# A change to a kernel

A Trainium2 kernel in raw Bass. Each change is traced through the code before it is run; then its result is given, and at the end why.

## The inputs

From the reference program:

~~~python
kernel_name = 'mk_gnn_resnorm_d2_gnn_r32_2594b8'
~~~

The reference program's inputs, by name, type and shape:

~~~text
x: float32 [3125, 16]
src: int32 [103125]
dst: int32 [103125]
edge_attr_13: float32 [103125, 13]
L0_gnn_W1: float32 [16, 16]
L0_gnn_b1: float32 [16]
L0_gnn_W2: float32 [16, 16]
L0_gnn_b2: float32 [16]
L1_gnn_fnet_w1: float32 [13, 32]
L1_gnn_fnet_b1: float32 [32]
L1_gnn_fnet_w2: float32 [32, 256]
L1_gnn_fnet_b2: float32 [256]
L1_gnn_gru_w_ih: float32 [48, 16]
L1_gnn_gru_w_hh: float32 [48, 16]
L1_gnn_gru_b_ih: float32 [48]
L1_gnn_gru_b_hh: float32 [48]
~~~

## The kernel

This version passes the check below. Parts that the changes do not touch are left out, as marked.

~~~python
import concourse.bass as bass
from concourse import mybir
from contextlib import ExitStack
NODES, FEAT, EDGES, EDGE_FEAT, HIDDEN = 3125, 16, 103125, 13, 32
P = 125
NT = NODES // P
# ... lines 7 to 26 stand in the diff
    with ctx:
        def sb(name, shape, dt=f32):
            return ctx.enter_context(nc.sbuf_tensor(name, shape, dt))
# ... lines 30 to 38 stand in the diff
        first_f = sb("first_f", [CH + 1, CHUNKS])
        ident = sb("ident", [P, P])
# ... lines 41 to 75 stand in the diff
        inv_deg = sb("inv_deg", [P, NT, 1])
# ... lines 77 to 79 left out
        flag_f = sb("flag_f", [1, 1])
# ... lines 81 to 93 stand in the diff
        dst_ready = sem("dst_ready")
        bases_ready = sem("bases_ready")
        flags_sum = sem("flags_sum")
        flag_ready = sem("flag_ready")
        v_step = sem("v_step")
        onehot_ready = sem("onehot_ready")
# ... lines 100 to 109 stand in the diff
        placed = sem("placed")
        added = sem("added")
        mlp_done = sem("mlp_done")
        hidden_ready = sem("hidden_ready")
# ... lines 114 to 116 left out
        g_hidden_copied = sem("g_hidden_copied")
        g_transposed = sem("g_transposed")
        g_hidden_ready = sem("g_hidden_ready")
        g_weights = sem("g_weights")
        g_prod_ready = sem("g_prod_ready")
        g_msg_ready = sem("g_msg_ready")
# ... lines 123 to 125 left out
        table_ready = sem("table_ready")
# ... lines 127 to 136 left out
        sqrt_in = sem("sqrt_in")
# ... lines 138 to 167 stand in the diff
                      (bih[:, :], bih_in.to_broadcast([P, GATES])), (bhh[:, :], bhh_in.to_broadcast([P, GATES]))]
# ... lines 169 to 183 stand in the diff
            sp.wait_ge(out_stored, 16)
        @block.gpsimd
        def _(pool):
            pool.wait_ge(flag_ready, 1)
            general = pool.value_load(flag_i[0:1, 0:1], min_val=0, max_val=1)
# ... lines 189 to 204 stand in the diff
                        pool.wait_ge(g_idx_ready, t + (1 + (ph - 1) * TILES))
                        pool.sem_inc(gather_turn, 1)
                        pool.indirect_dma_start(
                            out=g_x[:, :], out_offset=None, in_=tables[ph],
                            in_offset=bass.IndirectOffsetOnAxis(ap=g_idx[:, 0:1], axis=0)
                        ).then_inc(g_gathered[ph], 16)
                pool.nop()
# ... lines 212 to 235 stand in the diff
                if ph == GRU1:
                    act.wait_ge(hidden_ready, CHUNKS)
                if ph > DEG:
                    act.wait_ge(table_turned, ph)
                    for b in range(7):
                        w = min(4, NT - 4 * b) * P
# ... lines 242 to 254 stand in the diff
                with act.Else():
                    if ph == GCN1:
                        steps(act, relu_hidden)
# ... lines 258 to 264 stand in the diff
                    nc.scalar.activation(gate_i[:, :, 0:32], gate_i[:, :, 0:32], ACT.Sigmoid).then_inc(rz_out, 1)
# ... lines 266 to 271 left out
        def _(dve):
            chained = [0]
            def link(ins):
                chained[0] += 1
                ins.then_inc(v_step, 1)
                dve.wait_ge(v_step, chained[0])
# ... lines 278 to 289 stand in the diff
            from_chunk = hidden[:, TILES:2 * TILES]
            for n0, n1, b in ((0, half, 0), (half, TILES, 1)):
# ... lines 292 to 294 left out
                last = nc.vector.tensor_tensor(from_chunk[:, n0:n1].rearrange("p (c j) -> p c j", j=CH),
# ... lines 296 to 311 left out
            link(nc.vector.tensor_scalar(flag_f[:, :], bank[3][0:1, 0:1], 0.5, None, ALU.is_ge))
# ... lines 313 to 339 stand in the diff
                link(nc.vector.tensor_reduce(stat[:, :, :], y[:, :, :], AX.X, ALU.add))
# ... lines 341 to 344 left out
                nc.vector.tensor_scalar(var[:, :, :], var[:, :, :], 1.0 / FEAT, 1e-5, ALU.mult, ALU.add).then_inc(sqrt_in, 1)
                dve.wait_ge(sqrt_out, turn)
                link(nc.vector.reciprocal(var[:, :, :], var[:, :, :]))
                return nc.vector.tensor_tensor(to, y[:, :, :], var[:, :, :].to_broadcast([P, NT, FEAT]), ALU.mult)
# ... lines 349 to 376 stand in the diff
                        dve.wait_ge(mlp_done, CHUNKS)
                    with dve.Fori(0, TILES) as t:
                        if ph > DEG:
                            dve.wait_ge(g_blocks, t + (1 + ph * TILES))
# ... lines 381 to 387 stand in the diff
                                                           dst_f[:, ds(t, 1)], ALU.add, ALU.is_equal)
                        last.then_inc(g_wide_ready, 1)
                        if ph > DEG:
# ... lines 391 to 401 stand in the diff
                            part = acc[:, b * BLK:(b + 1) * BLK]
                            last = nc.vector.tensor_tensor(part, part, bank[b][0:FEAT, 0:BLK], ALU.add)
                        last.then_inc(g_added, 1)
                    dve.wait_ge(g_added, 1 + (ph + 1) * TILES)
                dve.nop().then_inc(node_free, 1)
                dve.wait_ge(node_sums, ph + 1)
                if ph == DEG:
                    count = bank[7][0:P, 0:NT * FEAT].rearrange("p (t f) -> p t f", f=FEAT)[:, :, 0:1]
                    nc.vector.tensor_scalar(stat[:, :, :], count, 1.0, None, ALU.max)
                    nc.vector.tensor_scalar(var[:, :, :], count, 1.0, None, ALU.add).then_inc(sqrt_in, 1)
                    dve.wait_ge(sqrt_out, 1)
                    link(nc.vector.reciprocal(dinv[:, :, :], var[:, :, :]))
                    link(nc.vector.reciprocal(inv_deg[:, :, :], stat[:, :, :]))
# ... lines 415 to 420 stand in the diff
                    link(nc.vector.tensor_tensor(y[:, :, :], y[:, :, :], gb[ph - GCN1][:, :].rearrange("p (o f) -> p o f", o=1)
                                                 .to_broadcast([P, NT, FEAT]), ALU.add))
                    dve.wait_ge(table_stored, 16 * ph)
                    dve.wait_ge(table_turned, ph)
                    if ph == GCN1:
                        link(nc.vector.tensor_scalar(y[:, :, :], y[:, :, :], 0.0, None, ALU.max))
                        nc.vector.tensor_tensor(table[:, :, :], y[:, :, :], dinv[:, :, :].to_broadcast([P, NT, FEAT]),
                                                ALU.mult).then_inc(table_ready, 1)
                    else:
# ... lines 430 to 435 stand in the diff
                    def bias(ap, w):
                        return ap.rearrange("p (o g) -> p o g", o=1).to_broadcast([P, NT, w])
                    for b in range(3):
# ... lines 439 to 442 left out
                        last = nc.vector.tensor_tensor(gate_h[:, t0:t1, :], bank[3 + b][0:P, 0:w].rearrange("p (t g) -> p t g", g=GATES),
# ... lines 444 to 446 left out
                    nc.vector.tensor_tensor(gate_i[:, :, 0:32], gate_i[:, :, 0:32], gate_h[:, :, 0:32], ALU.add).then_inc(rz_in, 1)
                    dve.wait_ge(rz_out, ph - GRU1 + 1)
                    link(nc.vector.tensor_tensor(gate_n[:, :, 0:16], gate_i[:, :, 0:16], gate_h[:, :, 32:48], ALU.mult))
                    nc.vector.tensor_tensor(gate_n[:, :, 0:16], gate_n[:, :, 0:16], gate_i[:, :, 32:48], ALU.add).then_inc(n_in, 1)
# ... lines 451 to 454 left out
                    if ph == GRU1:
# ... lines 456 to 461 stand in the diff
                        nc.vector.tensor_copy(y[:, :, :], z[:, :, :]).then_inc(out_ready, 1)
        @block.tensor
        def _(pe):
            mm = nc.tensor.matmul
            pe.wait_ge(dst_ready, 1)
            pe.wait_ge(consts_in, 16 * (N_CONSTS + 1))
# ... lines 468 to 470 left out
            mm(bank[2][0:SLOTS, 0:CHUNKS], slot_matrix[:, :], first_f[:, :], start=True, stop=True).then_inc(bases_ready, 1)
            pe.wait_ge(flags_sum, 1)
            mm(bank[3][0:1, 0:1], stat[:, 0, :], ones[:, 0:1], start=True, stop=True).then_inc(flags_sum, 1)
# ... lines 474 to 495 stand in the diff
                for j in range(CH):
                    if ph >= GRU1:
                        win = xwin[s][:, j * 128:(j + 1) * 128].rearrange("p (n i) -> p n i", i=FEAT)
                        for q in range(4):
# ... lines 500 to 511 stand in the diff
                    part = sums_sb[s][:, :].rearrange("p (m r) -> p r m", r=4)
                    for r in range(4):
                        mm(to, part[:, r, :], w2q[:, r, :], start=(r == 0), stop=False)
                    mm(to, xsum_sb[s][:, :], b2m[:, :], start=False, stop=True).then_inc(slotted, 1)
                else:
                    mm(to, xsum_sb[s][:, :], ident[0:FEAT, 0:FEAT], start=True, stop=True).then_inc(slotted, 1)
# ... lines 518 to 534 stand in the diff
                    for t in range(NT):
                        last = mm(bank[t // 4][0:FEAT, (t % 4) * P:(t % 4 + 1) * P], table[:, t, :], ident[:, :],
                                  start=True, stop=True)
# ... lines 538 to 571 stand in the diff
                        what = ones[:, 0:FEAT] if ph == DEG else g_x[:, :] if ph <= GCN2 else g_msg[:, :]
                        pe.wait_ge(g_wide_ready, t + (1 + ph * TILES))
                        pe.wait_ge(g_added, t + (1 + ph * TILES))
                        for b in range(BLOCKS):
                            last = mm(bank[b][0:FEAT, 0:BLK], what, wide[:, b * BLK:(b + 1) * BLK], start=True, stop=True)
                        last.then_inc(g_blocks, 1)
                pe.nop()
                pe.wait_ge(node_free, ph + 1)
                if ph == DEG:
                    for t in range(NT):
                        last = mm(bank[7][0:P, t * FEAT:(t + 1) * FEAT], acc_view(t), ident[0:FEAT, 0:FEAT], start=True, stop=True)
                    last.then_inc(node_sums, 1)
                elif ph <= GCN2:
# ... lines 585 to 597 stand in the diff
    import concourse.bacc as bacc
    from concourse.bass_utils import run_bass_kernel_spmd
    def flat(name, shape):
        return np.ascontiguousarray(np.asarray(inputs[name]).reshape(shape))
    def turned(name, shape):
        return np.ascontiguousarray(np.asarray(inputs[name]).reshape(shape).T)
    slot_matrix = np.concatenate([np.kron(np.eye(CH), np.ones((1, WIN))), np.tile(np.arange(WIN), (1, CH))])
# ... lines 605 to 611 stand in the diff
        "gw1": flat("L0_gnn_W1", (FEAT, FEAT)), "gb1": flat("L0_gnn_b1", (1, FEAT)),
# ... lines 613 to 617 left out
        "iota": np.tile(np.arange(BLK, dtype=np.float32), (P, 1)),
# ... lines 619 to 627 left out
~~~

## The check

Each version is built for the chip and then run in the instruction-level simulator with its race detector on. The run must end, and the outputs must be finite and agree with the reference within bounds. A version can fail by a data race, a semaphore race, a deadlock, NaN or inf, wrong values, a read of memory that it has not written, or a refusal by the build. The simulator fills memory that was never written with NaN and refuses most reads of bytes that still belong to an earlier tile.

## Change 1, to the kernel above

~~~diff
--- before.py
+++ after.py
@@ -7,20 +7,25 @@
 TILES = EDGES // P
 CH = 11
 CHUNKS = TILES // CH
+POOL_T = 5
+PE_T = CH - POOL_T
+KEYS = 5
+EC = PE_T * P
 WIN = 8
 SLOTS = CH * WIN
 SPAN = 64
 BLK = 456
 BLOCKS = 7
 ACCW = BLK * BLOCKS
+BASE, TURN = 32, 64
 GATES = 3 * FEAT
 CW = CH * HIDDEN
 XW = CH * WIN * FEAT
-PAIRS = 34
+QUADS = 17
 DEG, GCN1, GCN2, GRU1, GRU2 = range(5)
-def gnn_kernel(nc, x_in, src_in, dst_in, first_in, edge_t, w1_in, b1_in, gw1_in, gb1_in, gw2_in, gb2_in,
+def gnn_kernel(nc, x_in, src_in, src_flat, keys_in, dst_in, first_in, edge_t, w1_in, b1_in, gw1_in, gb1_in, gw2_in, gb2_in,
                w2_in, b2_in, wih_t, whh_t, bih_in, bhh_in, ident_in, iota_in, slot_in, out):
-    f32, i32 = mybir.dt.float32, mybir.dt.int32
+    f32, i32, bf16, f16 = mybir.dt.float32, mybir.dt.int32, mybir.dt.bfloat16, mybir.dt.float16
     ALU, ACT, AX = mybir.AluOpType, mybir.ActivationFunctionType, mybir.AxisListType
     ds = bass.ds
     ctx = ExitStack()
@@ -30,9 +35,8 @@
         def sem(name):
             return ctx.enter_context(nc.semaphore(name))
         src_i = sb("src_i", [P, TILES], i32)
-        dst_i = sb("dst_i", [P, TILES], i32)
         dst_f = sb("dst_f", [P, TILES])
-        onehot = sb("onehot", [P, TILES, WIN])
+        onehot = sb("onehot", [P, TILES, WIN], bf16)
         hidden = sb("hidden", [P, TILES * HIDDEN])
         slot_node = sb("slot_node", [SLOTS, CHUNKS])
         first_i = sb("first_i", [CH, CHUNKS], i32)
@@ -41,35 +45,49 @@
         iota = sb("iota", [P, BLK])
         slot_matrix = sb("slot_matrix", [CH + 1, SLOTS])
         ones = sb("ones", [P, P])
+        ones_half = sb("ones_half", [P, FEAT], bf16)
         w1b1 = sb("w1b1", [EDGE_FEAT + 1, HIDDEN])
         w2q = sb("w2q", [128, 4, FEAT])
         b2m = sb("b2m", [FEAT, FEAT])
         w2row = sb("w2row", [HIDDEN, FEAT * FEAT])
-        b2row = sb("b2row", [1, FEAT * FEAT])
         gw = [sb("gw1", [FEAT, FEAT]), sb("gw2", [FEAT, FEAT])]
         gb = [sb("gb1", [P, FEAT]), sb("gb2", [P, FEAT])]
         wih = sb("wih", [FEAT, GATES])
-        whh = sb("whh", [FEAT, GATES])
+        whh = sb("whh", [TURN + FEAT, GATES])[TURN:TURN + FEAT, :]
+        gw_self = [sb(f"gw_self{k}", [TURN + FEAT, FEAT])[TURN:TURN + FEAT, :] for k in range(2)]
         bih = sb("bih", [P, GATES])
         bhh = sb("bhh", [P, GATES])
-        idx = [sb(f"idx{s}", [P, CH], i32) for s in range(2)]
-        xsrc = [sb(f"xsrc{s}", [P, CH, FEAT]) for s in range(2)]
+        keys = sb("keys", [P, KEYS])
+        low_hot = sb("low_hot", [P, TILES, KEYS], bf16)
+        idx = [sb(f"idx{s}", [P, POOL_T], i32) for s in range(4)]
+        xsrc = [sb(f"xsrc{s}", [P, CH, FEAT]) for s in range(4)]
+        key_row = [sb(f"key_row{s}", [P, EC], f16) for s in range(4)]
+        key_hot = [sb(f"key_hot{s}", [P, KEYS, EC], bf16) for s in range(2)]
+        window = [sb(f"window{s}", [P, SLOTS]) for s in range(2)]
         hidden_ring = [sb(f"hidden_ring{s}", [P, CW]) for s in range(2)]
         sums_sb = [sb(f"sums_sb{s}", [128, CW]) for s in range(2)]
         xsum_sb = [sb(f"xsum_sb{s}", [FEAT, SLOTS]) for s in range(2)]
         slots_sb = [sb(f"slots_sb{s}", [SLOTS, FEAT]) for s in range(2)]
         place = [sb(f"place{s}", [SLOTS, SPAN]) for s in range(2)]
+        dst_i = hidden[:, 6 * TILES:7 * TILES].bitcast(i32)
+        low_f, key_f, key_p = (hidden[:, k * TILES:(k + 1) * TILES] for k in (2, 3, 4))
+        key_f16 = hidden[:, 5 * TILES:6 * TILES].bitcast(f16)[:, 0:TILES]
         scratch = sb("scratch", [P, 3 * NT * GATES])
         edges_sb = [scratch[0:EDGE_FEAT + 1, s * CH * P:(s + 1) * CH * P] for s in range(2)]
         xwin = [scratch[:, s * XW:(s + 1) * XW] for s in range(2)]
         wide = scratch[:, 0:ACCW]
         gate_i, gate_h, gate_n = (scratch[:, k * NT * GATES:(k + 1) * NT * GATES]
                                   .rearrange("p (t g) -> p t g", g=GATES) for k in range(3))
-        acc = sb("acc", [FEAT, ACCW])
-        table_t = sb("table_t", [FEAT, NODES])
+        rows = sb("rows", [TURN + FEAT, ACCW])
+        acc = rows[0:FEAT, :]
+        table_t = rows[TURN:TURN + FEAT, 0:NODES]
+        first_dst = rows[BASE:BASE + 1, 0:TILES].bitcast(i32)
+        b2row = rows[BASE:BASE + 1, TILES:TILES + FEAT * FEAT]
         x0 = sb("x0", [P, NT, FEAT])
         x1 = sb("x1", [P, NT, FEAT])
         table = sb("table", [P, NT, FEAT])
+        parts = sb("parts", [P, 3, NT, FEAT], bf16)
+        picked = sb("picked", [P, PE_T, KEYS, FEAT])
         y = sb("y", [P, NT, FEAT])
         z = sb("z", [P, NT, FEAT])
         dinv = sb("dinv", [P, NT, 1])
@@ -81,13 +99,15 @@
         flag_i = sb("flag_i", [1, 1], i32)
         g_idx = sb("g_idx", [P, 1], i32)
         g_x = sb("g_x", [P, FEAT])
-        g_hidden = sb("g_hidden", [P, HIDDEN])
-        g_hidden_t = sb("g_hidden_t", [HIDDEN, P])
-        g_prod = sb("g_prod", [P, FEAT, FEAT])
+        g_hidden = hidden_ring[1][:, 0:HIDDEN]
+        g_hidden_t = hidden_ring[0][0:HIDDEN, 0:P]
+        g_prod = picked[:, :, :, :].rearrange("p j b f -> p (j b) f")[:, 0:FEAT, :]
         g_msg = sb("g_msg", [P, FEAT])
         bank = [ctx.enter_context(nc.psum_tensor(f"bank{i}", [128, 512], f32)) for i in range(8)]
-        sum_bank, slot_bank, place_bank, mlp_bank = bank[0:2], bank[2:4], bank[4:6], bank[6:8]
+        sum_bank, slot_bank, place_bank, pick_bank, mlp_bank = bank[0:2], bank[2:4], bank[4:6], bank[6], bank[7]
         tables = [None] + [nc.dram_tensor(f"table_dram{k}", [NODES, FEAT], f32).ap() for k in range(1, 5)]
+        keys_dram = nc.dram_tensor("keys_dram", [P, TILES], f16).ap()
+        keys_flat = keys_dram.rearrange("(o p) t -> o (p t)", o=1)
         ints_in = sem("ints_in")
         consts_in = sem("consts_in")
         edges_in = [sem(f"edges_in{s}") for s in range(2)]
@@ -100,10 +120,19 @@
         acc_zero = sem("acc_zero")
         idx_ready = sem("idx_ready")
         gather_turn = sem("gather_turn")
-        gathered = [None] + [[sem(f"gathered{k}_{s}") for s in range(2)] for k in range(1, 5)]
+        gathered = [None] + [[sem(f"gathered{k}_{s}") for s in range(4)] for k in range(1, 5)]
+        keys_made = sem("keys_made")
+        keys_stored = sem("keys_stored")
+        key_row_in = [sem(f"key_row_in{s}") for s in range(4)]
+        key_hot_ready = sem("key_hot_ready")
+        parts_ready = sem("parts_ready")
+        pick_done = sem("pick_done")
+        picked_low = sem("picked_low")
+        xsrc_ready = sem("xsrc_ready")
         xwin_ready = sem("xwin_ready")
         place_ready = sem("place_ready")
         summed = sem("summed")
+        window_copied = sem("window_copied")
         xsum_copied = sem("xsum_copied")
         slotted = sem("slotted")
         slots_copied = sem("slots_copied")
@@ -138,30 +167,38 @@
         sqrt_out = sem("sqrt_out")
         out_ready = sem("out_ready")
         out_stored = sem("out_stored")
-        N_CONSTS = 20
+        N_CONSTS = 23
+        SLOT_USES = [len(range(r, CHUNKS, 4)) for r in range(4)]
         ROOTS = (DEG, GCN2, GRU2)
         def steps(eng, step):
-            for c in range(5):
-                step(c, c % 2)
-            with eng.Fori(0, PAIRS) as i:
-                step(i * 2 + 5, 1)
-                step(i * 2 + 6, 0)
-            for c in (73, 74):
-                step(c, c % 2)
+            for c in range(4):
+                step(c, c % 2, c % 4, c // 4 + 1)
+            with eng.Fori(0, QUADS) as i:
+                for k in range(4, 8):
+                    step(i * 4 + k, k % 2, k % 4, i + (k // 4 + 1))
+            for c in (72, 73, 74):
+                step(c, c % 2, c % 4, c // 4 + 1)
+        def later(c, n):
+            return not isinstance(c, int) or c >= n
+        def within(c, ahead):
+            return not isinstance(c, int) or c + ahead < CHUNKS
         def acc_view(t):
             return acc[:, 0:NODES].rearrange("f (p t) -> f t p", t=NT)[:, t, :]
         block = ctx.enter_context(nc.Block())
         @block.sync
         def _(sp):
-            sp.dma_start(dst_i[:, :], dst_in).then_inc(ints_in, 16)
+            sp.dma_start(dst_i, dst_in).then_inc(ints_in, 16)
             sp.dma_start(first_i[:, :], first_in).then_inc(ints_in, 16)
+            sp.dma_start(first_dst, dst_in[0:1, :]).then_inc(ints_in, 16)
             sp.dma_start(src_i[:, :], src_in).then_inc(ints_in, 16)
-            loads = [(ident[:, :], ident_in), (iota[:, :], iota_in), (slot_matrix[:, :], slot_in),
+            sp.dma_start(low_f.bitcast(i32), src_flat).then_inc(ints_in, 16)
+            loads = [(ident[:, :], ident_in), (iota[:, :], iota_in), (keys[:, :], keys_in), (slot_matrix[:, :], slot_in),
                      (x0[:, :, :], x_in.rearrange("(p t) f -> p t f", t=NT)),
                      (w1b1[0:EDGE_FEAT, :], w1_in), (w1b1[EDGE_FEAT:EDGE_FEAT + 1, :], b1_in),
-                     (b2m[:, :], b2_in.rearrange("a (i o) -> (a i) o", o=FEAT)), (b2row[:, :], b2_in),
+                     (b2m[:, :], b2_in.rearrange("a (i o) -> (a i) o", o=FEAT)), (b2row, b2_in),
                      (w2row[:, :], w2_in), (gw[0][:, :], gw1_in), (gw[1][:, :], gw2_in),
-                     (wih[:, :], wih_t), (whh[:, :], whh_t)]
+                     (wih[:, :], wih_t), (whh, whh_t),
+                     (gw_self[0], gw1_in), (gw_self[1], gw2_in)]
             loads += [(w2q[q * HIDDEN:(q + 1) * HIDDEN, :, :],
                        w2_in[:, q * 64:(q + 1) * 64].rearrange("k (i o) -> k i o", o=FEAT)) for q in range(4)]
             loads += [(gb[0][:, :], gb1_in.to_broadcast([P, FEAT])), (gb[1][:, :], gb2_in.to_broadcast([P, FEAT])),
@@ -169,15 +206,36 @@
             assert len(loads) == N_CONSTS + 1
             for to, what in loads:
                 sp.dma_start(to, what).then_inc(consts_in, 16)
+            sp.wait_ge(keys_made, 1)
+            sp.dma_start(keys_dram, key_f16).then_inc(keys_stored, 16)
+            sp.wait_ge(keys_stored, 16)
+            def load_keys(ph, c, r):
+                if later(c, 4):
+                    sp.wait_ge(key_hot_ready, c + ((ph - GCN1) * CHUNKS - 3))
+                sp.dma_start(key_row[r][:, :], keys_flat[:, ds(c * (CH * P) + POOL_T * P, EC)].to_broadcast([P, EC])
+                             ).then_inc(key_row_in[r], 16)
             def load_edges(c, s):
-                if not isinstance(c, int) or c >= 2:
+                if later(c, 2):
                     sp.wait_ge(mlp_done, c - 1)
                 sp.dma_start(edges_sb[s][0:EDGE_FEAT, :], edge_t[:, ds(c * (CH * P), CH * P)]).then_inc(edges_in[s], 16)
+            sp.wait_ge(flag_ready, 1)
+            general = sp.value_load(flag_i[0:1, 0:1], min_val=0, max_val=1)
             for k in range(1, 5):
                 sp.wait_ge(table_ready, k)
                 sp.dma_start(tables[k].rearrange("(p t) f -> p t f", t=NT), table[:, :, :]).then_inc(table_stored, 16)
-                if k == GCN1:
-                    steps(sp, load_edges)
+                def step(c, s, r, n):
+                    if within(c, 2):
+                        load_keys(k, c + 2, (r + 2) % 4)
+                    if k == GCN1:
+                        load_edges(c, s)
+                with sp.If(general < 1):
+                    load_keys(k, 0, 0)
+                    load_keys(k, 1, 1)
+                    steps(sp, step)
+                with sp.Else():
+                    if k == GCN1:
+                        steps(sp, lambda c, s, r, n: load_edges(c, s))
+                sp.nop()
             sp.wait_ge(table_stored, 64)
             sp.wait_ge(out_ready, 1)
             sp.dma_start(out.rearrange("(p t) f -> p t f", t=NT), y[:, :, :]).then_inc(out_stored, 16)
@@ -189,16 +247,16 @@
             for ph in range(GCN1, GRU2 + 1):
                 pool.wait_ge(table_stored, 16 * ph)
                 with pool.If(general < 1):
-                    def gather(c, s):
+                    def gather(c, s, r, n):
                         pool.wait_ge(idx_ready, c + (1 + (ph - 1) * CHUNKS))
-                        if not isinstance(c, int) or c >= 2:
-                            pool.wait_ge(summed, c + (ph * CHUNKS - 1))
+                        if later(c, 4):
+                            pool.wait_ge(summed, c + (ph * CHUNKS - 3))
                         pool.sem_inc(gather_turn, 1)
-                        for j in range(CH):
+                        for j in range(POOL_T):
                             pool.indirect_dma_start(
-                                out=xsrc[s][:, j, :], out_offset=None, in_=tables[ph],
-                                in_offset=bass.IndirectOffsetOnAxis(ap=idx[s][:, j:j + 1], axis=0)
-                            ).then_inc(gathered[ph][s], 16)
+                                out=xsrc[r][:, j, :], out_offset=None, in_=tables[ph],
+                                in_offset=bass.IndirectOffsetOnAxis(ap=idx[r][:, j:j + 1], axis=0)
+                            ).then_inc(gathered[ph][r], 16)
                     steps(pool, gather)
                 with pool.Else():
                     with pool.Fori(0, TILES) as t:
@@ -212,24 +270,30 @@
         @block.scalar
         def _(act):
             act.wait_ge(flag_ready, 1)
+            act.wait_ge(onehot_ready, 1)
             general = act.value_load(flag_i[0:1, 0:1], min_val=0, max_val=1)
-            def relu_hidden(c, s):
+            def relu_hidden(c, s, r, n):
                 act.wait_ge(mlp_done, c + 1)
-                nc.scalar.activation(hidden[:, ds(c * CW, CW)], mlp_bank[s][0:P, 0:CW], ACT.Relu).then_inc(hidden_ready, 1)
+                nc.scalar.activation(hidden[:, ds(c * CW, CW)], mlp_bank[0:P, 0:CW], ACT.Relu).then_inc(hidden_ready, 1)
             def copy_hidden(ph, c, s):
-                if not isinstance(c, int) or c >= 2:
+                if later(c, 2):
                     act.wait_ge(summed, c + (ph * CHUNKS - 1))
                 nc.scalar.activation(hidden_ring[s][:, :], hidden[:, ds(c * CW, CW)], ACT.Copy).then_inc(hidden_copied, 1)
+            def copy_window(ph, c, s):
+                if later(c, 2):
+                    act.wait_ge(summed, c + (ph * CHUNKS - 1))
+                nc.scalar.activation(window[s][:, :].rearrange("p (j n) -> p j n", n=WIN), onehot[:, ds(c * CH, CH), :], ACT.Copy
+                                     ).then_inc(window_copied, 1)
             def copy_sums(ph, c, s):
                 act.wait_ge(summed, c + (1 + ph * CHUNKS))
-                if not isinstance(c, int) or c >= 2:
+                if later(c, 2):
                     act.wait_ge(slotted, c + (ph * CHUNKS - 1))
                 if ph >= GRU1:
                     nc.scalar.activation(sums_sb[s][:, :], sum_bank[s][:, 0:CW], ACT.Copy)
                 nc.scalar.activation(xsum_sb[s][:, :], sum_bank[s][0:FEAT, CW:CW + SLOTS], ACT.Copy).then_inc(xsum_copied, 1)
             def copy_slots(ph, c, s):
                 act.wait_ge(slotted, c + (1 + ph * CHUNKS))
-                if not isinstance(c, int) or c >= 2:
+                if later(c, 2):
                     act.wait_ge(placed, c + (ph * CHUNKS - 1))
                 nc.scalar.activation(slots_sb[s][:, :], slot_bank[s][0:SLOTS, 0:FEAT], ACT.Copy).then_inc(slots_copied, 1)
             for ph in range(DEG, GRU2 + 1):
@@ -242,13 +306,15 @@
                         last = nc.scalar.activation(table_t[:, 4 * b * P:4 * b * P + w], bank[b][0:FEAT, 0:w], ACT.Copy)
                     last.then_inc(table_t_ready, 1)
                 with act.If(general < 1):
-                    def step(c, s):
+                    def step(c, s, r, n):
                         if ph == GCN1:
-                            relu_hidden(c, s)
+                            relu_hidden(c, s, r, n)
+                        if ph > DEG:
+                            copy_window(ph, c, s)
                         if ph >= GRU1:
                             copy_hidden(ph, c, s)
                         copy_sums(ph, c, s)
-                        if not isinstance(c, int) or c >= 1:
+                        if later(c, 1):
                             copy_slots(ph, c - 1, 1 - s)
                     steps(act, step)
                     copy_slots(ph, CHUNKS - 1, 0)
@@ -258,7 +324,7 @@
                     if ph >= GRU1:
                         with act.Fori(0, TILES) as t:
                             act.wait_ge(g_transposed, t + (2 + (ph - GRU1) * TILES))
-                            nc.scalar.activation(g_hidden_t[:, :], bank[7][0:HIDDEN, 256:256 + P], ACT.Copy).then_inc(g_hidden_ready, 1)
+                            nc.scalar.activation(g_hidden_t, bank[7][0:HIDDEN, 256:256 + P], ACT.Copy).then_inc(g_hidden_ready, 1)
                 act.nop()
                 if ph >= GRU1:
                     act.wait_ge(rz_in, ph - GRU1 + 1)
@@ -278,12 +344,24 @@
             for free in (g_blocks, g_added, g_transposed, g_prod_ready):
                 dve.sem_inc(free, 1)
             nc.vector.memset(ones[:, :], 1.0)
+            nc.vector.memset(ones_half[:, :], 1.0)
             link(nc.vector.memset(first_f[:, :], 1.0))
-            dve.wait_ge(ints_in, 48)
+            dve.wait_ge(ints_in, 80)
             nc.vector.tensor_copy(first_f[0:CH, :], first_i[:, :])
-            nc.vector.tensor_copy(dst_f[:, :], dst_i[:, :]).then_inc(dst_ready, 1)
+            nc.vector.tensor_copy(dst_f[:, :], dst_i).then_inc(dst_ready, 1)
             dve.wait_ge(dst_ready, 1)
             dve.wait_ge(consts_in, 16 * (N_CONSTS + 1))
+            for src, twice in ((low_f.bitcast(i32), key_f), (src_i[:, :], key_p)):
+                link(nc.vector.tensor_copy(twice, src))
+                link(nc.vector.tensor_scalar(twice, twice, -2.0, 1.0 / KEYS, ALU.add, ALU.mult))
+                link(nc.vector.tensor_scalar(twice, twice, 12582912.0, None, ALU.add))
+                link(nc.vector.tensor_scalar(twice, twice, -12582912.0, None, ALU.add))
+            nc.vector.tensor_copy(key_f16, key_f).then_inc(keys_made, 1)
+            link(nc.vector.tensor_copy(low_f, src_i[:, :]))
+            link(nc.vector.scalar_tensor_tensor(low_f, key_p, -float(KEYS), low_f, ALU.mult, ALU.add))
+            link(nc.vector.tensor_tensor(low_hot[:, :, :], low_f.rearrange("p (t o) -> p t o", o=1).to_broadcast([P, TILES, KEYS]),
+                                         iota[:, 0:KEYS].rearrange("p (o w) -> p o w", o=1).to_broadcast([P, TILES, KEYS]),
+                                         ALU.is_equal))
             dve.wait_ge(bases_ready, 1)
             half = 35 * CH
             rel = hidden[:, 0:TILES]
@@ -313,27 +391,57 @@
             link(nc.vector.tensor_copy(flag_i[:, :], flag_f[:, :]))
             dve.nop().then_inc(flag_ready, 1)
             general = dve.value_load(flag_i[0:1, 0:1], min_val=0, max_val=1)
-            def add_placed(ph, c, s):
-                first = dve.value_load(dst_i[0:1, ds(c * CH, 1) if not isinstance(c, int) else slice(c * CH, c * CH + 1)],
-                                       min_val=0, max_val=NODES - 1)
+            def window_first(c):
+                return dve.value_load(first_dst[0:1, ds(c * CH, 1)], min_val=0, max_val=NODES - 1)
+            def add_placed(ph, c, s, first):
                 dve.wait_ge(placed, c + (1 + ph * CHUNKS))
-                if not isinstance(c, int) or c >= 1:
+                if later(c, 1):
                     dve.wait_ge(added, c + ph * CHUNKS)
-                window = acc[:, ds(first, SPAN)]
-                nc.vector.tensor_tensor(window, window, place_bank[s][0:FEAT, 0:SPAN], ALU.add).then_inc(added, 1)
+                nodes = acc[:, ds(first, SPAN)]
+                nc.vector.tensor_tensor(nodes, nodes, place_bank[s][0:FEAT, 0:SPAN], ALU.add).then_inc(added, 1)
+            def take_idx(ph, c, r, n):
+                if later(c, 4):
+                    dve.wait_ge(gathered[ph][r], (n - 1) * (16 * POOL_T))
+                nc.vector.tensor_copy(idx[r][:, :], src_i[:, ds(c * CH, POOL_T)]).then_inc(idx_ready, 1)
+            def make_key_hot(ph, c, s, r, n):
+                dve.wait_ge(key_row_in[r], (n + (ph - GCN1) * SLOT_USES[r]) * 16)
+                if later(c, 2):
+                    dve.wait_ge(pick_done, c + ((ph - GCN1) * CHUNKS - 1))
+                for a in range(KEYS):
+                    last = nc.vector.tensor_scalar(key_hot[s][:, a, :], key_row[r][:, :], keys[:, a:a + 1], None, ALU.is_equal)
+                last.then_inc(key_hot_ready, 1)
+            def pick_low(ph, c, r):
+                dve.wait_ge(pick_done, c + (1 + (ph - GCN1) * CHUNKS))
+                if later(c, 4):
+                    dve.wait_ge(summed, c + (ph * CHUNKS - 3))
+                nc.vector.tensor_tensor(
+                    picked[:, :, :, :].rearrange("p j b f -> p (j b) f"),
+                    pick_bank[0:P, 0:PE_T * KEYS * FEAT].rearrange("p (m f) -> p m f", f=FEAT),
+                    low_hot[:, ds(c * CH + POOL_T, PE_T), :].rearrange("p j (b o) -> p (j b) o", o=1)
+                    .to_broadcast([P, PE_T * KEYS, FEAT]), ALU.mult).then_inc(picked_low, 1)
+                dve.wait_ge(picked_low, c + (1 + (ph - GCN1) * CHUNKS))
+                nc.vector.tensor_reduce(xsrc[r][:, POOL_T:CH, :], picked[:, :, :, :].rearrange("p j b f -> p j f b"),
+                                        AX.X, ALU.add).then_inc(xsrc_ready, 1)
+            def split_table():
+                link(nc.vector.tensor_copy(parts[:, 0, :, :], table[:, :, :]))
+                link(nc.vector.tensor_tensor(z[:, :, :], table[:, :, :], parts[:, 0, :, :], ALU.subtract))
+                link(nc.vector.tensor_copy(parts[:, 1, :, :], z[:, :, :]))
+                link(nc.vector.tensor_tensor(z[:, :, :], z[:, :, :], parts[:, 1, :, :], ALU.subtract))
+                nc.vector.tensor_copy(parts[:, 2, :, :], z[:, :, :]).then_inc(parts_ready, 1)
             def make_place(ph, c, s):
-                if not isinstance(c, int) or c >= 2:
+                if later(c, 2):
                     dve.wait_ge(placed, c + (ph * CHUNKS - 1))
                 nc.vector.tensor_scalar(place[s][:, :], iota[0:SLOTS, 0:SPAN], slot_node[:, ds(c, 1)], None,
                                         ALU.is_equal).then_inc(place_ready, 1)
-            def widen(ph, c, s, users):
-                dve.wait_ge(gathered[ph][s], users * (16 * CH))
+            def widen(ph, c, s, r, n):
+                dve.wait_ge(gathered[ph][r], n * (16 * POOL_T))
                 if ph >= GRU1:
-                    if not isinstance(c, int) or c >= 2:
+                    dve.wait_ge(xsrc_ready, c + (1 + (ph - GCN1) * CHUNKS))
+                    if later(c, 2):
                         dve.wait_ge(summed, c + (ph * CHUNKS - 1))
                     nc.vector.tensor_tensor(
                         xwin[s].rearrange("p (j n i) -> p j n i", n=WIN, i=FEAT),
-                        xsrc[s][:, :, :].rearrange("p j (o i) -> p j o i", o=1).to_broadcast([P, CH, WIN, FEAT]),
+                        xsrc[r][:, :, :].rearrange("p j (o i) -> p j o i", o=1).to_broadcast([P, CH, WIN, FEAT]),
                         onehot[:, ds(c * CH, CH), :].rearrange("p j (n o) -> p j n o", o=1).to_broadcast([P, CH, WIN, FEAT]),
                         ALU.mult).then_inc(xwin_ready, 1)
             def normalise(to, turn):
@@ -349,28 +457,29 @@
             for ph in range(DEG, GRU2 + 1):
                 link(nc.vector.memset(acc[:, :], 0.0))
                 with dve.If(general < 1):
-                    def step(c, s, users):
+                    def step(c, s, r, n):
+                        if ph > DEG and within(c, 2):
+                            make_key_hot(ph, c + 2, s, (r + 2) % 4, n + (r + 2) // 4)
+                        if later(c, 2):
+                            first = window_first(c - 2)
                         if ph > DEG:
-                            if c is not None and not (isinstance(c, int) and c == CHUNKS - 1):
-                                other = users - 1 if s == 0 else users
-                                if not isinstance(c, int) or c >= 1:
-                                    dve.wait_ge(gathered[ph][1 - s], other * (16 * CH))
-                                nc.vector.tensor_copy(idx[1 - s][:, :], src_i[:, ds(c * CH + CH, CH)]).then_inc(idx_ready, 1)
-                            widen(ph, c, s, users)
+                            if within(c, 3):
+                                take_idx(ph, c + 3, (r + 3) % 4, n + (r + 3) // 4)
+                            widen(ph, c, s, r, n)
                         make_place(ph, c, s)
-                        if not isinstance(c, int) or c >= 2:
-                            add_placed(ph, c - 2, s)
+                        if later(c, 2):
+                            add_placed(ph, c - 2, s, first)
+                        if ph > DEG and within(c, 1):
+                            pick_low(ph, c + 1, (r + 1) % 4)
                     if ph > DEG:
-                        nc.vector.tensor_copy(idx[0][:, :], src_i[:, 0:CH]).then_inc(idx_ready, 1)
-                    for c in range(5):
-                        step(c, c % 2, c // 2 + 1)
-                    with dve.Fori(0, PAIRS) as i:
-                        step(i * 2 + 5, 1, i + 3)
-                        step(i * 2 + 6, 0, i + 4)
+                        for c in range(3):
+                            take_idx(ph, c, c, 1)
+                        make_key_hot(ph, 0, 0, 0, 1)
+                        make_key_hot(ph, 1, 1, 1, 1)
+                        pick_low(ph, 0, 0)
+                    steps(dve, step)
                     for c in (73, 74):
-                        step(c, c % 2, c // 2 + 1)
-                    add_placed(ph, 73, 1)
-                    add_placed(ph, 74, 0)
+                        add_placed(ph, c, c % 2, window_first(c))
                     dve.wait_ge(added, (ph + 1) * CHUNKS)
                 with dve.Else():
                     if ph == GCN1:
@@ -381,7 +490,7 @@
                             nc.vector.tensor_copy(g_idx[:, :], src_i[:, ds(t, 1)]).then_inc(g_idx_ready, 1)
                         if ph >= GRU1:
                             dve.wait_ge(g_transposed, t + (1 + (ph - GRU1) * TILES))
-                            nc.vector.tensor_copy(g_hidden[:, :], hidden[:, ds(t * HIDDEN, HIDDEN)]).then_inc(g_hidden_copied, 1)
+                            nc.vector.tensor_copy(g_hidden, hidden[:, ds(t * HIDDEN, HIDDEN)]).then_inc(g_hidden_copied, 1)
                         dve.wait_ge(g_blocks, t + (1 + ph * TILES))
                         for b in range(BLOCKS):
                             last = nc.vector.tensor_scalar(wide[:, b * BLK:(b + 1) * BLK], iota[:, :], float(b * BLK),
@@ -391,11 +500,11 @@
                             dve.wait_ge(g_gathered[ph], t * 16 + 16)
                         if ph >= GRU1:
                             dve.wait_ge(g_weights, t + (1 + (ph - GRU1) * TILES))
-                            nc.vector.tensor_tensor(g_prod[:, :, :], bank[7][0:P, 0:FEAT * FEAT].rearrange("p (i o) -> p i o", o=FEAT),
+                            nc.vector.tensor_tensor(g_prod, bank[7][0:P, 0:FEAT * FEAT].rearrange("p (i o) -> p i o", o=FEAT),
                                                     g_x[:, :].rearrange("p (i o) -> p i o", o=1).to_broadcast([P, FEAT, FEAT]),
                                                     ALU.mult).then_inc(g_prod_ready, 1)
                             dve.wait_ge(g_prod_ready, t + (2 + (ph - GRU1) * TILES))
-                            nc.vector.tensor_reduce(g_msg[:, :], g_prod[:, :, :].rearrange("p i o -> p o i"), AX.X, ALU.add).then_inc(g_msg_ready, 1)
+                            nc.vector.tensor_reduce(g_msg[:, :], g_prod.rearrange("p i o -> p o i"), AX.X, ALU.add).then_inc(g_msg_ready, 1)
                         dve.wait_ge(g_blocks, t + (2 + ph * TILES))
                         dve.wait_ge(g_added, t + (1 + ph * TILES))
                         for b in range(BLOCKS):
@@ -415,6 +524,8 @@
                     link(nc.vector.memset(scratch[0:EDGE_FEAT + 1, 0:2 * CH * P], 1.0))
                     nc.vector.tensor_tensor(table[:, :, :], x0[:, :, :], dinv[:, :, :].to_broadcast([P, NT, FEAT]),
                                             ALU.mult).then_inc(table_ready, 1)
+                    dve.wait_ge(table_ready, 1)
+                    split_table()
                 elif ph <= GCN2:
                     conv = bank[7][0:P, 0:NT * FEAT].rearrange("p (t f) -> p t f", f=FEAT)
                     link(nc.vector.tensor_tensor(y[:, :, :], conv, dinv[:, :, :].to_broadcast([P, NT, FEAT]), ALU.mult))
@@ -430,6 +541,8 @@
                         link(nc.vector.tensor_tensor(y[:, :, :], y[:, :, :], x0[:, :, :], ALU.add))
                         link(normalise(x1[:, :, :], 2))
                         nc.vector.tensor_copy(table[:, :, :], x1[:, :, :]).then_inc(table_ready, 1)
+                    dve.wait_ge(table_ready, ph + 1)
+                    split_table()
                 else:
                     def wide3(ap, w):
                         return ap.to_broadcast([P, NT, w])
@@ -456,6 +569,8 @@
                         dve.wait_ge(table_stored, 16 * ph)
                         dve.wait_ge(table_turned, ph)
                         nc.vector.tensor_copy(table[:, :, :], y[:, :, :]).then_inc(table_ready, 1)
+                        dve.wait_ge(table_ready, ph + 1)
+                        split_table()
                     else:
                         link(nc.vector.tensor_tensor(y[:, :, :], y[:, :, :], x1[:, :, :], ALU.add))
                         link(normalise(z[:, :, :], 3))
@@ -474,22 +589,35 @@
             pe.wait_ge(flag_ready, 1)
             general = pe.value_load(flag_i[0:1, 0:1], min_val=0, max_val=1)
             pe.wait_ge(onehot_ready, 1)
-            def edge_mlp(c, s, users):
-                pe.wait_ge(edges_in[s], users * 16)
-                if not isinstance(c, int) or c >= 2:
-                    pe.wait_ge(hidden_ready, c - 1)
+            def edge_mlp(c, s, r, n):
+                pe.wait_ge(edges_in[s], (n * 2 - 1 + r // 2) * 16)
+                if later(c, 1):
+                    pe.wait_ge(hidden_ready, c)
                 for j in range(CH):
-                    last = mm(mlp_bank[s][0:P, j * HIDDEN:(j + 1) * HIDDEN], edges_sb[s][:, j * P:(j + 1) * P],
+                    last = mm(mlp_bank[0:P, j * HIDDEN:(j + 1) * HIDDEN], edges_sb[s][:, j * P:(j + 1) * P],
                               w1b1[:, :], start=True, stop=True)
                 last.then_inc(mlp_done, 1)
-            def window_sums(ph, c, s, users):
-                if not isinstance(c, int) or c >= 2:
+            def pick(ph, c, s):
+                pe.wait_ge(key_hot_ready, c + (1 + (ph - GCN1) * CHUNKS))
+                if later(c, 1):
+                    pe.wait_ge(picked_low, c + (ph - GCN1) * CHUNKS)
+                for j in range(PE_T):
+                    to = pick_bank[0:P, j * KEYS * FEAT:(j + 1) * KEYS * FEAT]
+                    for a in range(KEYS):
+                        for k in range(3):
+                            last = mm(to, key_hot[s][:, a, j * P:(j + 1) * P], parts[:, k, a * KEYS:(a + 1) * KEYS, :],
+                                      start=(a == 0 and k == 0), stop=(a == KEYS - 1 and k == 2))
+                last.then_inc(pick_done, 1)
+            def window_sums(ph, c, s, r, n):
+                if later(c, 2):
                     pe.wait_ge(xsum_copied, c + (ph * CHUNKS - 1))
                 if ph == DEG:
-                    mm(sum_bank[s][0:FEAT, CW:CW + SLOTS], ones[:, 0:FEAT], onehot[:, ds(c * CH, CH), :],
+                    mm(sum_bank[s][0:FEAT, CW:CW + SLOTS], ones_half[:, :], onehot[:, ds(c * CH, CH), :],
                        start=True, stop=True).then_inc(summed, 1)
                     return
-                pe.wait_ge(gathered[ph][s], users * (16 * CH))
+                pe.wait_ge(gathered[ph][r], n * (16 * POOL_T))
+                pe.wait_ge(window_copied, c + (1 + (ph - GCN1) * CHUNKS))
+                pe.wait_ge(xsrc_ready, c + (1 + (ph - GCN1) * CHUNKS))
                 if ph >= GRU1:
                     pe.wait_ge(xwin_ready, c + (1 + (ph - GRU1) * CHUNKS))
                     pe.wait_ge(hidden_copied, c + (1 + (ph - GRU1) * CHUNKS))
@@ -500,12 +628,12 @@
                             mm(sum_bank[s][q * 32:(q + 1) * 32, j * 32:(j + 1) * 32],
                                hidden_ring[s][:, j * HIDDEN:(j + 1) * HIDDEN], win[:, :, q * 4:(q + 1) * 4],
                                start=True, stop=True, tile_position=(0, 32 * q))
-                    last = mm(sum_bank[s][0:FEAT, CW + j * WIN:CW + (j + 1) * WIN], xsrc[s][:, j, :],
-                              onehot[:, ds(c * CH + j, 1), :], start=True, stop=True)
+                    last = mm(sum_bank[s][0:FEAT, CW + j * WIN:CW + (j + 1) * WIN], xsrc[r][:, j, :],
+                              window[s][:, j * WIN:(j + 1) * WIN], start=True, stop=True)
                 last.then_inc(summed, 1)
             def slot_sums(ph, c, s):
                 pe.wait_ge(xsum_copied, c + (1 + ph * CHUNKS))
-                if not isinstance(c, int) or c >= 2:
+                if later(c, 2):
                     pe.wait_ge(slots_copied, c + (ph * CHUNKS - 1))
                 to = slot_bank[s][0:SLOTS, 0:FEAT]
                 if ph >= GRU1:
@@ -518,17 +646,9 @@
             def place_slots(ph, c, s):
                 pe.wait_ge(slots_copied, c + (1 + ph * CHUNKS))
                 pe.wait_ge(place_ready, c + (1 + ph * CHUNKS))
-                if not isinstance(c, int) or c >= 2:
+                if later(c, 2):
                     pe.wait_ge(added, c + (ph * CHUNKS - 1))
                 mm(place_bank[s][0:FEAT, 0:SPAN], slots_sb[s][:, :], place[s][:, :], start=True, stop=True).then_inc(placed, 1)
-            def pe_steps(step):
-                for c in range(5):
-                    step(c, c % 2, c // 2 + 1)
-                with pe.Fori(0, PAIRS) as i:
-                    step(i * 2 + 5, 1, i + 3)
-                    step(i * 2 + 6, 0, i + 4)
-                for c in (73, 74):
-                    step(c, c % 2, c // 2 + 1)
             for ph in range(DEG, GRU2 + 1):
                 if ph > DEG:
                     pe.wait_ge(table_ready, ph)
@@ -538,34 +658,39 @@
                     last.then_inc(table_turned, 1)
                     pe.wait_ge(table_t_ready, ph)
                 with pe.If(general < 1):
-                    def step(c, s, users):
+                    def step(c, s, r, n):
+                        if ph > DEG and within(c, 1):
+                            pick(ph, c + 1, 1 - s)
                         if ph == GCN1:
-                            edge_mlp(c, s, users)
-                        window_sums(ph, c, s, users)
-                        if not isinstance(c, int) or c >= 1:
+                            edge_mlp(c, s, r, n)
+                        window_sums(ph, c, s, r, n)
+                        if later(c, 1):
                             slot_sums(ph, c - 1, 1 - s)
-                        if not isinstance(c, int) or c >= 2:
+                        if later(c, 2):
                             place_slots(ph, c - 2, s)
                     if ph == GRU1:
                         pe.wait_ge(hidden_ready, CHUNKS)
-                    pe_steps(step)
+                    if ph > DEG:
+                        pe.wait_ge(parts_ready, ph)
+                        pick(ph, 0, 0)
+                    steps(pe, step)
                     slot_sums(ph, 74, 0)
                     place_slots(ph, 73, 1)
                     place_slots(ph, 74, 0)
                 with pe.Else():
                     if ph == GCN1:
-                        pe_steps(edge_mlp)
+                        steps(pe, edge_mlp)
                         pe.wait_ge(hidden_ready, CHUNKS)
                     with pe.Fori(0, TILES) as t:
                         if ph >= GRU1:
                             pe.wait_ge(g_prod_ready, t + (1 + (ph - GRU1) * TILES))
                             pe.wait_ge(g_hidden_copied, t + (1 + (ph - GRU1) * TILES))
-                            mm(bank[7][0:HIDDEN, 256:256 + P], g_hidden[:, :], ident[:, :],
+                            mm(bank[7][0:HIDDEN, 256:256 + P], g_hidden, ident[:, :],
                                start=True, stop=True).then_inc(g_transposed, 1)
                             pe.wait_ge(g_hidden_ready, t + (1 + (ph - GRU1) * TILES))
                             weights = bank[7][0:P, 0:FEAT * FEAT]
-                            mm(weights, g_hidden_t[:, :], w2row[:, :], start=True, stop=False)
-                            mm(weights, ones[0:1, :], b2row[:, :], start=False, stop=True).then_inc(g_weights, 1)
+                            mm(weights, g_hidden_t, w2row[:, :], start=True, stop=False)
+                            mm(weights, ones[BASE:BASE + 1, :], b2row, start=False, stop=True).then_inc(g_weights, 1)
                             pe.wait_ge(g_msg_ready, t + (1 + (ph - GRU1) * TILES))
                         if ph > DEG:
                             pe.wait_ge(g_gathered[ph], t * 16 + 16)
@@ -585,13 +710,13 @@
                     for t in range(NT):
                         to = bank[7][0:P, t * FEAT:(t + 1) * FEAT]
                         mm(to, acc_view(t), gw[ph - GCN1][:, :], start=True, stop=False)
-                        last = mm(to, table_t[:, t * P:(t + 1) * P], gw[ph - GCN1][:, :], start=False, stop=True)
+                        last = mm(to, table_t[:, t * P:(t + 1) * P], gw_self[ph - GCN1], start=False, stop=True)
                     last.then_inc(node_sums, 1)
                 else:
                     for t in range(NT):
                         at = slice((t % 10) * GATES, (t % 10 + 1) * GATES)
                         mm(bank[t // 10][0:P, at], acc_view(t), wih[:, :], start=True, stop=True)
-                        last = mm(bank[3 + t // 10][0:P, at], table_t[:, t * P:(t + 1) * P], whh[:, :], start=True, stop=True)
+                        last = mm(bank[3 + t // 10][0:P, at], table_t[:, t * P:(t + 1) * P], whh, start=True, stop=True)
                     last.then_inc(node_sums, 1)
 def kernel(**inputs):
     import numpy as np
@@ -605,7 +730,8 @@
     slot_matrix[0] -= 1
     arrays = {
         "x": flat("x", (NODES, FEAT)),
-        "src": turned("src", (TILES, P)), "dst": turned("dst", (TILES, P)),
+        "src": turned("src", (TILES, P)), "src_flat": flat("src", (P, TILES)),
+        "keys": np.arange(P * KEYS, dtype=np.float32).reshape(P, KEYS), "dst": turned("dst", (TILES, P)),
         "first": np.ascontiguousarray(np.asarray(inputs["dst"])[::P].reshape(CHUNKS, CH).T),
         "edge_t": turned("edge_attr_13", (EDGES, EDGE_FEAT)),
         "w1": flat("L1_gnn_fnet_w1", (EDGE_FEAT, HIDDEN)), "b1": flat("L1_gnn_fnet_b1", (1, HIDDEN)),
~~~

### Trace

1. Hunks in order.
- Constants and signature: CH splits into POOL_T=5 gathered tiles and PE_T=6 tiles picked by matmul. QUADS=17.
- SBUF: onehot becomes bf16. New keys, low_hot, key_row×4, key_hot×2, window×2, parts, picked; idx and xsrc become rings of 4. dst_i and the key scratch alias `hidden`; acc, table_t, first_dst and b2row share `rows`.
- PSUM: bank 6 is pick_bank, bank 7 the only mlp_bank.
- Semaphores: keys_made, keys_stored, key_row_in, key_hot_ready, parts_ready, pick_done, picked_low, xsrc_ready, window_copied.
- sync: key store, flag load, key loads per phase. gpsimd: 5 gathers per chunk. scalar: copy_window. vector: key arithmetic, make_key_hot, pick_low, split_table. tensor: pick, gw_self, row bases 32 and 64.
- Host: src_flat and keys.

2. Does SBUF still fit? The budget is about 208 KiB = 212,992 bytes per partition.
- src_i 3300, dst_f 3300, onehot 13200, hidden 105600: 125,400.
- slot_node, first_i, first_f 900; ident, iota, slot_matrix, ones, ones_half 3208: 129,508.
- Weights 2624, keys 20, low_hot 8250: 140,402.
- idx 80, xsrc 2816, key_row 6000, key_hot 15000, window 704: 165,002.
- hidden_ring 2816, sums_sb 2816, xsum/slots/place 1344, scratch 14400, rows 12768: 199,146.
- Five node tables 8000, parts 2400, picked 1920: 211,466.
- Small tensors add about 640, if the left-out lines 77 to 79 are [P, NT, 1] columns: near 212,106.

Rounding each tensor to 32 bytes would add about 490, giving near 212,600. It fits narrowly, resting on those three lines.

3. Constants. `loads` counts 4+1+2+2+3+2+2 = 16, then 4 w2q, 2 gb, bih and bhh: 24 = N_CONSTS+1. ints_in receives 5×16 = 80, which matches `dve.wait_ge(ints_in, 80)`.

4. Are the aliases in `hidden` overwritten early? key_f16 is columns 4125 to 4949, written later by `relu_hidden`. The sync queue waits `keys_stored, 16` before any load_edges; tensor waits edges_in, scalar waits mlp_done. The store therefore ends first. dst_i is read only into dst_f, and value loads now use first_dst. The scalar engine's flag_ready wait follows the vector setup. The left-out lines 296 to 311 are not judged.

In `rows`, acc is partitions 0–15, first_dst and b2row partition 32 at disjoint columns, and table_t 64–79. The acc memset touches neither neighbour. The largest acc window ends at 3124+64 = 3188, below 3192.

5. Key arithmetic. For src = 5q+r, (src−2)/5 = q+(r−2)/5, so rounding with 12582912 gives q. low is r, 0 to 4. Keys reach 624, exact in f16. Node p*25+t has key p*5+t//5 and low t%5; keys[p,a] = 5p+a, and `parts[:, k, a*KEYS:(a+1)*KEYS, :]` is that block. src_flat is in edge order: chunk 74 loads from 74*1375+625 = 102375 for 750 and ends at 103125, the end of the tensor. The three bf16 parts carry the fp32 value, so accuracy holds.

6. Loop counts. Python 0–3, loop c = 4i+k for 4–71, then 72–74: 75 steps. At k=6, i=8: c=38, s=0, r=2, n=10 = 38//4+1. edges_in waits (20−1+1)*16 = 320, the 20th use of slot 0, equal to 38//2+1. SLOT_USES = 19,19,19,18. Step 71 with `within(c, 3)` reaches 74, in bounds.

7. Ring hazards.
- key_row: load c waits key_hot_ready c−3, so chunk c−4 has been consumed.
- key_hot: make c waits pick_done c−1, chunk c−2.
- idx: take waits gathered (n−1)*80, so all five old gathers have read it; at most one group of five is live per gathered semaphore.
- xsrc: both writers wait summed c−3, chunk c−4.
- window: waits summed for c−2.

At a phase change, table_ready, table_stored and table_turned supply the order for the unwaited first trips of sync, gpsimd and scalar.

8. PSUM. pick writes 6*80 = 480 columns, inside one bank. Each j group closes before the next start; by the Trainium skill's "PSUM" page a start clears bits, not data, so finished columns remain. pick(c) waits picked_low for c−1, so vector reading and tensor writing never meet. Bank 6 serves the transposes too, and table_t_ready precedes pick. edge_mlp(c) waits `hidden_ready, c`. In GCN1, relu(74) precedes the scalar copy that releases slot_sums(74), so bank 7 is free before conv.

9. Does `gw_self` collide with the first half of conv? `acc_view` enters at row 0, table_t at row 64, both writing bank 7. The Trainium skill's "PSUM" page warns that different row tiles must not write one bank at once. On silicon this is a real question. Both matmuls are on the tensor queue, where matmuls start and complete in program order, so the sum has a defined order; whether the simulator flags overlap within that engine does not follow from the code. The risk stays open. The b2row pair raises the same question in the general branch only. In the GRU phases the two products use banks 0–2 and 3–5.

10. Deadlock, middle step c.
- Vector make_key_hot(c+2) needs pick(c), issued at tensor step c−1, which needs key_hot(c) and picked_low through c−1, both from vector step c−2.
- Tensor step c starts with pick(c+1), needing pick_low(c), done at vector step c−1. Its window_sums(c) needs window_copied(c), which scalar issues before waiting summed(c), and xwin from vector step c, issued before add_placed.
- add_placed(c−2) needs place_slots(c−2) at tensor step c. pick_low(c+1) then needs pick(c+1), already issued.
- sync step c needs key_hot(c−2), vector step c−4.

Everything points backwards. First trip: vector makes hot 0 and 1, tensor picks 0 after parts_ready, vector reduces 0, then steps begin. Last: `within` drops pick(75), key_hot(75) and idx(75).

11. `picked` is a single buffer. RAW is closed by `dve.wait_ge(picked_low, ...)`. For WAR, the next multiply in the GCN phases is not behind an xsrc_ready wait on vector; for chunks 1 and 2 only its in-order pipe separates it from the earlier reduce. The Trainium skill's Vector page has the next op start only when the pipe is empty and reports stale data for reads after writes, so the earlier reads are finished. This closes for the machine; a stricter detector could object.

12. split_table overwrites parts after pick_low(74) has waited pick_done, so old reads are over. parts_ready reaches ph before phase ph. z is scratch here; its use in left-out lines 451 to 454 is not judged.

13. Operand legality. pick is bf16 by bf16, DEG's ones_half and onehot are both bf16, and window is copied back to fp32 to match xsrc. Bases 32 and 64 are quadrant starts with both operands on the same base. No engine other than vector, scalar or tensor touches PSUM.

14. Weighing: counts, rings, arithmetic and order close. Open are the row-tile overlap of step 9, the same-engine WAR of step 11 and the narrow space. The riskiest new access is the single pick_bank, closed by `pe.wait_ge(picked_low, c + (ph - GCN1) * CHUNKS)`. The forecast is a pass, with a race report as the likeliest failure.

Verdict before the run: it passes the check (chance of passing: 77 in 100).

### Result

The version failed with a data race.

~~~text
RaceCondition: Single-core race (core 0)
WRITE(picked) without proper synchronization with prior op READ(picked) which is DVE instruction #212, but this WRITE is only synchronized with DVE instructions through #211.
Prior Instruction I-2863 : DVE TensorReduce wait:S[picked_low]>=1 out=[dt.float32@xsrc0_set+80:[[176, 125], [1, 96]]] in=[dt.float32@picked_set:[[480, 125], [80, 6], [1, 16], [16, 5]]] op=AluOpType.add axis=AxisListType.X  update:S[xsrc_ready]++1
Current Instruction I-2875 : DVE TensorTensor wait:S[pick_done]>=2 out=[dt.float32@picked_set:[[480, 125], [1, 480]]] in=[dt.float32@bank6_set:[[512, 125], [1, 480]], dt.bfloat16@low_hot_set+80:[[4125, 125], [1, 30], [0, 16]]] op=AluOpType.mult  update:S[picked_low]++1
~~~

## Why change 1 failed

Another version passed the same check. Against the failing version (the hunks that bear on the fault; 2 others are left out):

~~~diff
--- before.py
+++ after.py
@@ -414,6 +417,8 @@
                 dve.wait_ge(pick_done, c + (1 + (ph - GCN1) * CHUNKS))
                 if later(c, 4):
                     dve.wait_ge(summed, c + (ph * CHUNKS - 3))
+                if later(c, 1):
+                    dve.wait_ge(xsrc_ready, c + (ph - GCN1) * CHUNKS)
                 nc.vector.tensor_tensor(
                     picked[:, :, :, :].rearrange("p j b f -> p (j b) f"),
                     pick_bank[0:P, 0:PE_T * KEYS * FEAT].rearrange("p (m f) -> p m f", f=FEAT),
@@ -527,8 +532,10 @@
                     dve.wait_ge(table_ready, 1)
                     split_table()
                 elif ph <= GCN2:
-                    conv = bank[7][0:P, 0:NT * FEAT].rearrange("p (t f) -> p t f", f=FEAT)
-                    link(nc.vector.tensor_tensor(y[:, :, :], conv, dinv[:, :, :].to_broadcast([P, NT, FEAT]), ALU.mult))
+                    edges_part, self_part = (bank[b][0:P, 0:NT * FEAT].rearrange("p (t f) -> p t f", f=FEAT) for b in (7, 6))
+                    link(nc.vector.tensor_copy(y[:, :, :], edges_part))
+                    link(nc.vector.tensor_tensor(y[:, :, :], y[:, :, :], self_part, ALU.add))
+                    link(nc.vector.tensor_tensor(y[:, :, :], y[:, :, :], dinv[:, :, :].to_broadcast([P, NT, FEAT]), ALU.mult))
                     link(nc.vector.tensor_tensor(y[:, :, :], y[:, :, :], gb[ph - GCN1][:, :].rearrange("p (o f) -> p o f", o=1)
                                                  .to_broadcast([P, NT, FEAT]), ALU.add))
                     dve.wait_ge(table_stored, 16 * ph)
@@ -708,9 +715,9 @@
                     last.then_inc(node_sums, 1)
                 elif ph <= GCN2:
                     for t in range(NT):
-                        to = bank[7][0:P, t * FEAT:(t + 1) * FEAT]
-                        mm(to, acc_view(t), gw[ph - GCN1][:, :], start=True, stop=False)
-                        last = mm(to, table_t[:, t * P:(t + 1) * P], gw_self[ph - GCN1], start=False, stop=True)
+                        at = slice(t * FEAT, (t + 1) * FEAT)
+                        mm(bank[7][0:P, at], acc_view(t), gw[ph - GCN1][:, :], start=True, stop=True)
+                        last = mm(bank[6][0:P, at], table_t[:, t * P:(t + 1) * P], gw_self[ph - GCN1], start=True, stop=True)
                     last.then_inc(node_sums, 1)
                 else:
                     for t in range(NT):
~~~

`picked` is one buffer, and `pick_low` uses it twice per chunk. The multiply writes it with `.then_inc(picked_low, 1)`. After `dve.wait_ge(picked_low, ...)`, the reduce reads it with `.then_inc(xsrc_ready, 1)`.

In GCN1, chunk 0's reduce is I-2863 (#212). Chunk 1's multiply is I-2875, with `wait:S[pick_done]>=2`. That count comes from `pick` for chunk 1, which waited for `key_hot_ready` 2 and `picked_low` 1. It therefore vouches for chunk 0's multiply (likely #211), but not for the reduce behind it. In the GCN phases no DVE wait on `xsrc_ready` stands between the two, because the one in `widen` is under `if ph >= GRU1:`.

The rule comes from the message: between two VectorE compute instructions, as here, a write must be synchronized with an earlier read of the same bytes, even on one engine.

The repair adds `dve.wait_ge(xsrc_ready, c + (ph - GCN1) * CHUNKS)` before the multiply. At c=1 in GCN1 it waits for 1, chunk 0's reduce. This orders the pair, a cure.

Whether a chip would be harmed is unclear. The Trainium skill's "VectorE: DVE Perf Modes" reports stale same-engine reads after writes, but does not settle a write after a read. Chip behaviour was not run.

The trace in hindsight. Step 11 went wrong. It named the exact pair, "only its in-order pipe separates it from the earlier reduce", then closed it for the machine on pipeline drain. It added that "a stricter detector could object", and step 14 listed the pair as open, yet the forecast was a pass. The check runs with the race detector on. Step 14 also called `pick_bank` the riskiest new access, while the buffer that failed was `picked`.

The cited page calls the drain "not a data-visibility fence" and adds that an unheld next op starts earlier, so it did not support "the earlier reads are finished". Following `pick_done` back to `picked_low` 1, and finding no wait on `xsrc_ready`, would have shown the gap at c=1.

Step 9 was right to leave the row-tile risk open. Its remark that matmul program order gives the sum a defined order does not answer the skill's "PSUM" page, which leaves it to software to keep different row tiles out of one bank at once. The passing version sends the conv halves to `bank[7]` and `bank[6]`, so it lacks that hazard. The similar pair in the general branch, `g_hidden_t` at row 0 and `b2row` at row 32, is not changed in the printed repair. Neither hazard is named by the message.

To carry over. When a change adds a single scratch buffer reused on each trip, trace the next write's wait back to the last read, in every phase. Queue order on VectorE did not satisfy this check's race detector.
